# A change to a kernel

A Trainium2 kernel in raw Bass. Each change is traced through the code before it is run; then its result is given, and at the end why.

## The inputs

From the reference program:

~~~python
kernel_name = 'mk_adj_preln_d1_adj_r2_8a8af9'
_drawn_inputs = setup_inputs
def setup_inputs(seed: int=0):
    np.random.seed(seed)
    _w = jnp.asarray
    def _rec_inputs():
        import jax
        import jax.numpy as jnp
        _gk = jax.random.key(seed)
        x = -0.000929 + 1 * jax.random.normal(jax.random.fold_in(_gk, 1), (4096, 128), jnp.float32)
        _w = (1.0 + jnp.arange(4096, dtype=jnp.float32)) ** (-0.5)
        _w = _w / _w.mean()
        _pij = jnp.clip(0.00390625 * _w[:, None] * _w[None, :], 0.0, 1.0)
        _a = jax.random.uniform(jax.random.fold_in(_gk, 2), (4096, 4096)) < _pij
        _af = _a.astype(jnp.float32)
        _af = _af * jax.random.uniform(jax.random.fold_in(_gk, 3), (4096, 4096), jnp.float32, 0.05, 1)
        adj = _af
        return (x, adj)
    x, adj = _rec_inputs()
    def _L0_gnn_setup():
        import jax, jax.numpy as jnp
        import numpy as np
        N = 4096
        F_IN = 128
        F_OUT = 128
        ALPHA = 0.2
        NEG_INF = -9000000000000000.0
        def _signed_adj(key, n, p=0.002):
            r = jax.random.uniform(key, (n, n), dtype=jnp.float32)
            return jnp.where(r < p, 1.0, jnp.where(r > 1.0 - p, -1.0, 0.0)).astype(jnp.float32)
        key = jax.random.key(seed)
        k_h, k_na, k_ea, k_w, k_a = jax.random.split(key, 5)
        h = jax.random.normal(k_h, (N, F_IN), dtype=jnp.float32)
        node_adj = _signed_adj(k_na, N)
        edge_adj = _signed_adj(k_ea, N)
        lim_w = 1.414 * np.sqrt(6.0 / (F_IN + F_OUT))
        W = jax.random.uniform(k_w, (F_IN, F_OUT), dtype=jnp.float32, minval=-lim_w, maxval=lim_w)
        lim_a = 1.414 * np.sqrt(6.0 / (2 * F_OUT + 1))
        a = jax.random.uniform(k_a, (2 * F_OUT, 1), dtype=jnp.float32, minval=-lim_a, maxval=lim_a)
        return {'h': h, 'node_adj': node_adj, 'edge_adj': edge_adj, 'W': W, 'a': a}
    _L0_gnn_all = _L0_gnn_setup()
    _L0_gnn_in = {k: v for k, v in _L0_gnn_all.items() if k in ('W', 'a')}
    del _L0_gnn_all
    return {'x': x, 'adj': adj, 'L0_gnn_W': _L0_gnn_in['W'], 'L0_gnn_a': _L0_gnn_in['a']}
def setup_inputs(seed=0):
    import zlib
    import numpy as np
    out = dict(_drawn_inputs(seed))
    spreads = {}
    factors = {}
    for name, (base, spread) in spreads.items():
        noise = np.random.default_rng([zlib.crc32(name.encode()), seed]).standard_normal(out[name].shape)
        drawn = base * np.exp(spread * noise) if base else spread * noise
        out[name] = jnp.asarray(drawn.astype(out[name].dtype))
    for name, factor in factors.items():
        out[name] = (out[name] * factor).astype(out[name].dtype)
    return out
~~~

## The kernel

This version passes the check below. Parts that the changes do not touch are left out, as marked.

~~~python
import numpy as np
import concourse.bass as bass
from concourse import mybir
from contextlib import ExitStack
P = 128
FP32 = mybir.dt.float32
FP32R = mybir.dt.float32r
BF16 = mybir.dt.bfloat16
INT32 = mybir.dt.int32
ALU = mybir.AluOpType
ACT = mybir.ActivationFunctionType
AX = mybir.AxisListType
EPS = 1e-5
# ... lines 14 to 66 stand in the diff
    class S:
        x_sb = sb("x_sb", [P, T, F])
        hw = sb("hw", [P, T, F])
        uv = sb("uv", [P, T, 2])
        ident = sb("ident", [P, P])
        ones = sb("ones", [P, P])
        flag = sb("flag", [P, 1], INT32)
    return S
def main_path(nc, S, x, adj, W, a, out):
# ... lines 76 to 85 stand in the diff
    x_sb, hw, uv, ident, ones = S.x_sb, S.hw, S.uv, S.ident, S.ones
    with ExitStack() as ctx:
        def sb(name, shape, dt=FP32):
            return ctx.enter_context(nc.sbuf_tensor(name, shape, dt))
        def sem(name):
            return ctx.enter_context(nc.semaphore(name))
        W_aug = sb("W_aug", [P, F + 2])
        W_T = sb("W_T", [P, F])
        a_sb = sb("a_sb", [P, 2])
        stats = sb("stats", [P, T, 6])
        mv = sb("mv", [P, T, 2])
        var_eps = sb("var_eps", [P, T])
        std = sb("std", [P, T])
        rstd0 = sb("rstd0", [P, T])
        newton = sb("newton", [P, T])
# ... lines 101 to 131 stand in the diff
        const_ready = sem("const_ready")
        wT_done = sem("wT_done")
        wT_copied = sem("wT_copied")
# ... lines 135 to 140 left out
        hT_copied = sem("hT_copied")
        hw_done = sem("hw_done")
        hw_copied = sem("hw_copied")
# ... lines 144 to 188 stand in the diff
            nc.gpsimd.memset(ones[:, :], 1.0).then_inc(const_ready, 1)
# ... lines 190 to 216 stand in the diff
        @block.scalar
        def _(act):
            act.dma_start(W_aug[:, 0:F], W[:, :]).then_inc(w_loaded, 16)
            for c in range(2):
                act.dma_start(a_sb[:, c:c + 1], a[c * F:(c + 1) * F, :]).then_inc(w_loaded, 16)
            act.wait_ge(wT_done, 1)
            nc.scalar.activation(W_T[:, :], ps[:, 0, 0:F], ACT.Copy).then_inc(wT_copied, 1)
            act.wait_ge(wa_done, 1)
            nc.scalar.activation(W_aug[:, F:F + 2], ps[:, 1, 0:2], ACT.Copy).then_inc(wa_copied, 1)
            act.wait_ge(var_ready, 1)
            nc.scalar.activation(std[:, :], var_eps[:, :], ACT.Sqrt).then_inc(std_ready, 1)
            for g in range(NG):
                act.wait_ge(hT_done, g + 1)
# ... lines 230 to 278 stand in the diff
            nc.tensor.matmul(ps[:, 1, 0:2], W_T[:, :], a_sb[:, :], start=True, stop=True).then_inc(wa_done, 1)
            pe.wait_ge(wa_copied, 1)
            def project(g):
# ... lines 282 to 284 left out
                for k in range(GRP):
                    b = 4 + 2 * (g % 2) + k // 2
                    o = 256 * (k % 2)
                    mm = nc.tensor.matmul(ps[:, b, o:o + F + 2], hT[:, g % 2, k * P:(k + 1) * P], W_aug[:, :],
                                          start=True, stop=True)
                mm.then_inc(hw_done, 1)
            for g in range(NG):
                pe.wait_ge(xn_ready, g + 1)
# ... lines 293 to 369 stand in the diff
            def link(ins, step=None):
                if step is None:
                    steps[0] += 1
# ... lines 373 to 380 stand in the diff
                for t in range(g * XG, (g + 1) * XG):
                    last = nc.vector.bn_stats(stats[:, t, :], x_sb[:, t, :])
            link(last)
            for t in range(T):
                last = nc.vector.bn_aggr(mv[:, t, :], stats[:, t, :])
            link(last)
            nc.vector.tensor_scalar(var_eps[:, :], mv[:, :, 1], EPS, None, ALU.add).then_inc(var_ready, 1)
            v.wait_ge(std_ready, 1)
            link(nc.vector.reciprocal(rstd0[:, :], std[:, :]))
            link(nc.vector.tensor_tensor(newton[:, :], rstd0[:, :], rstd0[:, :], ALU.mult))
            link(nc.vector.tensor_tensor(newton[:, :], newton[:, :], var_eps[:, :], ALU.mult))
            link(nc.vector.tensor_scalar(newton[:, :], newton[:, :], -0.5, 1.5, ALU.mult, ALU.add))
# ... lines 393 to 399 stand in the diff
                v.wait_ge(hw_done, g + 1)
                b = 4 + 2 * (g % 2)
                src = ps[:, b:b + 2, :].rearrange("p b (h c) -> p (b h) c", h=2)
                nc.vector.tensor_copy(hw[:, g * GRP:(g + 1) * GRP, :], src[:, :, 0:F])
                nc.vector.tensor_copy(uv[:, g * GRP:(g + 1) * GRP, :], src[:, :, F:F + 2]).then_inc(hw_copied, 1)
            v.wait_ge(hw_copied, NG)
            rest = uv[:, :, 0]
            for k in range(3):
                part = cols[:, :, U_COLS.start + k]
                copied = nc.vector.tensor_copy(part, rest)
                if k < 2:
                    link(copied)
                    link(nc.vector.tensor_tensor(u_rest[:, k, :], rest, part, ALU.subtract))
# ... lines 413 to 516 stand in the diff
            link(nc.vector.tensor_reduce(verdict[:, 0:1], check[:, 0, :], AX.X, ALU.max))
            nc.vector.tensor_tensor(verdict[:, 2:3], verdict[:, 0:1], verdict[:, 1:2], ALU.max).then_inc(row_bad, 1)
            v.wait_ge(all_bad, 1)
            link(nc.vector.tensor_copy(S.flag[:, :], verdict[:, 3:4]))
def general_path(nc, S, adj, out):
    N = adj.shape[0]
    T, F = S.hw.shape[1], S.hw.shape[2]
    BIG = 2.0 ** 53
    GRP = 4
    NG = T // GRP
    hw, uv, x_sb, ident, ones = S.hw, S.uv, S.x_sb, S.ident, S.ones
    out_rows = out.rearrange("(t p) f -> p t f", p=P)
    adj_rows = adj.rearrange("(t p) n -> p t n", p=P)
    with ExitStack() as ctx:
        def sb(name, shape, dt=FP32):
            return ctx.enter_context(nc.sbuf_tensor(name, shape, dt))
        def sem(name):
            return ctx.enter_context(nc.semaphore(name))
        bcast = sb("bcast", [P, 2, N])
        row = sb("row", [P, N])
# ... lines 537 to 546 left out
        gps = ctx.enter_context(nc.psum_tensor("gps", [P, 8, 512], FP32))
# ... lines 548 to 565 left out
        def _(sp):
            with sp.If(flagged(sp)):
                with sp.Fori(0, T) as i:
                    sp.wait_ge(g_rowused, i + 1)
                    sp.dma_start(row[:, :], adj_rows[:, bass.ds(i, 1), :].rearrange("p a n -> p (a n)")).then_inc(g_row, 16)
                with sp.Fori(0, T) as i:
                    sp.wait_ge(g_rowused, i + 1 + T)
                    sp.dma_start(row[:, :], adj_rows[:, bass.ds(i, 1), :].rearrange("p a n -> p (a n)")).then_inc(g_row, 16)
                    sp.wait_ge(g_out, i + 1)
                    sp.dma_start(out_rows[:, bass.ds(i, 1), :], out_t[:, :].rearrange("p (a f) -> p a f", a=1)).then_inc(g_stored, 16)
                sp.wait_ge(g_stored, 16 * T)
        @block.scalar
        def _(act):
            with act.If(flagged(act)):
                with act.Fori(0, T) as i:
                    act.wait_ge(g_t, i + 1)
                    nc.scalar.activation(prob[:, :], t1[:, :], ACT.Exp, bias=stat[:, 1:2], scale=-BIG,
                                         accum_out=stat[:, 2:3]).then_inc(g_p, 1)
# ... lines 584 to 588 left out
        def _(pe):
            with pe.If(flagged(pe)):
                for r in range(2):
                    with pe.Fori(0, T) as i:
                        pe.wait_ge(g_diag, i + 1 + r * T)
                        for c in range(2):
                            mm = nc.tensor.matmul(gps[:, c, 0:P], ones[:, :], diag[:, c, :], start=True, stop=True)
                        mm.then_inc(g_bc, 1)
                with pe.Fori(0, T) as i:
                    pe.wait_ge(g_q, i + 1)
                    for g in range(NG):
                        if g >= 4:
                            pe.wait_ge(g_qTc, i * NG + g - 3)
                        for k in range(GRP):
                            b = g * GRP + k
                            tr = nc.tensor.transpose(gps[:, g % 4, k * P:(k + 1) * P], t2[:, b * P:(b + 1) * P], ident[:, :])
# ... lines 605 to 662 left out
def build(nc, x, adj, W, a, out):
    N, F = x.shape
    with ExitStack() as ctx:
        S = shared_tensors(nc, ctx, N // P, F)
# ... lines 667 to 669 left out
def kernel(**inputs):
# ... lines 671 to 674 left out
    for name in _INS:
        arr = np.ascontiguousarray(inputs[name])
        arrays[f"in_{name}"] = arr
        args.append(nc.dram_tensor(f"in_{name}", arr.shape, mybir.dt.from_np(arr.dtype), kind="ExternalInput").ap())
# ... lines 679 to 682 left out
~~~

## The check

Each version is built for the chip and then run in the instruction-level simulator with its race detector on. The run must end, and the outputs must be finite and agree with the reference within bounds. A version can fail by a data race, a semaphore race, a deadlock, NaN or inf, wrong values, a read of memory that it has not written, or a refusal by the build. The simulator fills memory that was never written with NaN and refuses most reads of bytes that still belong to an earlier tile. The race detector takes semaphore waits and drains, with what follows from them, as order. Queue order serves between TensorE's matmuls and transposes, except in the row-tile case below; on another engine it does not order a compute instruction's write after an earlier compute instruction's read, whatever the distance. It also counts as data races, when nothing orders them, two engines on one PSUM bank and 32-partition quadrant, reads included; two matmuls from different row tiles of one tiling mode into one bank and quadrant; and two Pool instructions in which different Q7 cores both read or both write the same 16 partitions, the cores being counted from each operand's start partition. A wait on an engine's compute instruction covers its earlier compute instructions. Most reads of SBUF or PSUM bytes last written under another tensor's name are refused, padding included.

## Change 1, to the kernel above

~~~diff
--- before.py
+++ after.py
@@ -14,53 +14,57 @@
 ALPHA = 0.2
 Z_LOW, Z_HIGH = 1e-18, 1e30
 SCORE_HIGH = 70.0
-CB = 8
+QT, CB = 4, 2
+LOADED, MASKS, TRANSPOSED, EVACUATED, RESULTS = 12, 4, 2, 4, 2
+AHEAD = 2
+OUTPUT_AFTER = 6
 F_COLS, U_COLS, ONE_COL, N_COLS = slice(0, 3), slice(3, 6), 6, 7
-class Group:
-    def __init__(self, phase, q0, pairs, low, blocks):
-        self.phase, self.q0, self.pairs, self.low = phase, q0, pairs, low
-        self.first = 0 if phase == 1 else low // CB
-        self.C = blocks // CB - self.first
-        self.gaps = {}
-        self.positions = [(h, self.first + c) for h in range(2) for c in range(self.C)]
-    def product(self, c):
-        return self.phase == 2 or c < self.low // CB
-    def transposed_slot(self, pos):
-        return pos % 3
-    def evacuated_slot(self, pos):
-        return pos % {4: 4, 3: 3, 2: 4, 1: 2}[self.C]
-    def act_masks(self):
-        if self.phase == 1:
-            return [p for p, (h, c) in enumerate(self.positions) if self.product(c)]
-        return [p for p in range(2 * self.C) if p % 2 == 0]
+MASKED, PRODUCT, OUTPUT = "masked", "product", "output"
+class Item:
+    def __init__(self, kind, visit, columns=None, pos=None):
+        self.kind, self.visit, self.columns, self.pos = kind, visit, columns, pos
+class Visit:
+    def __init__(self, number, phase, q, columns, known):
+        self.number, self.phase, self.q = number, phase, q
+        if phase == 2:
+            self.items = [Item(PRODUCT, self, c) for c in range(known, columns)]
+        else:
+            newest = QT // CB
+            masked = [Item(MASKED, self, c) for c in range(known, columns)]
+            old = [Item(PRODUCT, self, c) for c in range(max(known - newest, 0))]
+            key = lambda items, shift: [((k + shift) / len(items), it) for k, it in enumerate(items)]
+            mixed = sorted(key(masked, 0.0) + key(old, 0.5), key=lambda e: e[0])
+            self.items = [it for _, it in mixed] + [Item(PRODUCT, self, c) for c in range(max(known - newest, 0), known)]
+        for pos, it in enumerate(self.items):
+            it.pos = pos
+        self.chunks = len(self.items)
+        products = [it for it in self.items if it.kind == PRODUCT]
+        self.first_product, self.last_product = (products[0], products[-1]) if products else (None, None)
 def schedule(T):
-    blocks = T
-    bounds = [(0, 5, 0), (5, 4, 8), (9, 4, 16), (13, 3, 24)]
-    groups = [Group(phase, q0, pairs, low, blocks) for phase in (1, 2) for q0, pairs, low in bounds]
-    n = tile = masks = pair = 0
-    loads = [0] * (2 * blocks // CB)
-    for g in groups:
-        g.n0, g.tile0, g.masks0, g.pair0, g.loads0 = n, tile, masks, pair, list(loads)
-        n += g.pairs * 2 * g.C
-        tile += 2 * g.pairs
-        masks += g.pairs * len(g.act_masks())
-        pair += g.pairs
-        for s in range(2 * g.C):
-            loads[s] += g.pairs
-    for name, slot_of, far in (("load_gap", lambda g, p: p, 8), ("transposed_gap", Group.transposed_slot, 3),
-                               ("evacuated_gap", Group.evacuated_slot, 4)):
-        last = {}
-        for g in groups:
-            gaps = [far] * (2 * g.C)
-            for i in range(g.pairs):
-                for p in range(2 * g.C):
-                    n = g.n0 + i * 2 * g.C + p
-                    s = slot_of(g, p)
-                    if s in last:
-                        gaps[p] = min(gaps[p], n - last[s])
-                    last[s] = n
-            g.gaps[name] = gaps
-    return groups
+    quads, per_quad, columns = T // QT, QT // CB, T // CB
+    order = [(1, q) for q in range(quads)] + [(2, 0)] + [(2, q) for q in range(quads - 1, 0, -1)]
+    visits = [Visit(v, phase, q, columns, q * per_quad) for v, (phase, q) in enumerate(order)]
+    items, outputs, chunks = [], [], 0
+    for visit in visits:
+        for it in visit.items:
+            items.append(it)
+            chunks += 1
+            if outputs and chunks == outputs[0][0]:
+                items.append(Item(OUTPUT, outputs.pop(0)[1]))
+        visit.chunks_done = chunks
+        if visit.phase == 2:
+            outputs.append((chunks + OUTPUT_AFTER, visit))
+    items += [Item(OUTPUT, visit) for _, visit in outputs]
+    chunk = mask = product = outputs_done = 0
+    for n, it in enumerate(items):
+        it.n, it.chunk, it.mask, it.product = n, chunk, mask, product
+        if it.kind == OUTPUT:
+            it.number = outputs_done
+            outputs_done += 1
+        chunk += it.kind != OUTPUT
+        mask += it.kind == MASKED
+        product += it.kind == PRODUCT
+    return visits, items
 def shared_tensors(nc, ctx, T, F):
     def sb(name, shape, dt=FP32):
         return ctx.enter_context(nc.sbuf_tensor(name, shape, dt))
@@ -76,10 +80,12 @@
     N, F = x.shape
     T = N // P
     CW = CB * P
+    QW = QT * P
+    CHUNK = CB * QW
     GRP = 4
     NG = T // GRP
     XG = 8
-    groups = schedule(T)
+    visits, items = schedule(T)
     x_rows = x.rearrange("(t p) f -> p t f", p=P)
     out_rows = out.rearrange("(t p) f -> p t f", p=P)
     adj_rows = adj.rearrange("(t p) n -> p t n", p=P)
@@ -101,31 +107,38 @@
         rstd = sb("rstd", [P, T])
         hT = sb("hT", [P, 2, GRP * P])
         u_rest = sb("u_rest", [P, 2, T])
-        loaded_rows = sb("loaded_rows", [P, 2 * T // CB, CW])
-        high = sb("high", [P, 4, CW], FP32R)
-        low = sb("low", [P, 4, CW], FP32R)
-        mask = sb("mask", [P, 4, CW], BF16)
-        scratch = sb("scratch", [P, 2, CW], BF16)
+        ident_bf = sb("ident_bf", [P, P], BF16)
+        loaded_rows = sb("loaded_rows", [P, LOADED, CHUNK])
+        row_mask = sb("row_mask", [P, MASKS, CHUNK], BF16)
+        high = sb("high", [P, EVACUATED, CHUNK], FP32R)
+        low = sb("low", [P, EVACUATED, CHUNK], FP32R)
+        mask = sb("mask", [P, EVACUATED, CHUNK], BF16)
+        unused = sb("unused", [P, 2, CHUNK], BF16)
         G_high = sb("G_high", [P, T, F], FP32R)
         G_low = sb("G_low", [P, T, F], FP32R)
         cols = sb("cols", [P, T, N_COLS + 1], BF16)
-        G_pair = sb("G_pair", [P, 2, F])
-        f_pair = sb("f_pair", [P, 2])
-        f_rest = sb("f_rest", [P, 2, 2])
-        f_parts = sb("f_parts", [P, 2, 3], BF16)
-        acc = sb("acc", [P, T, F])
+        G_quad = sb("G_quad", [P, QT, F])
+        f_quad = sb("f_quad", [P, QT])
+        f_rest = sb("f_rest", [P, 2, QT])
+        f_parts = sb("f_parts", [P, QT, 3], BF16)
+        product_T = sb("product_T", [P, T * P])
+        xn = product_T[:, :].rearrange("p (t f) -> p t f", f=F)
+        out_rows_sb = sb("out_rows_sb", [P, 2, QT, F])
         sums = sb("sums", [P, T, N_COLS + 1])
         e_plus = sb("e_plus", [P, T])
         Z = sb("Z", [P, T])
-        joined = sb("joined", [P, 2, F])
-        small = sb("small", [P, 8])
-        least = sb("least", [P, 2 * T // CB])
-        least_loaded = sb("least_loaded", [P, 2 * T // CB])
+        Z_held = sb("Z_held", [P, T])
+        Z_inverse = sb("Z_inverse", [P, T])
+        small = sb("small", [P, QT])
+        Z_parts = sb("Z_parts", [P, QT, 3])
+        least = sb("least", [P, T // QT * T // CB])
+        first_max = sb("first_max", [P, 1])
         shift = sb("shift", [P, 1])
-        scores = sb("scores", [P, 2])
+        scores = sb("scores", [P, QT])
         check = sb("check", [P, 4, T])
         verdict = sb("verdict", [P, 4])
         ps = ctx.enter_context(nc.psum_tensor("ps", [P, 8, 512], FP32))
+        PRODUCT_BANK, SUMS_BANK = 2 * TRANSPOSED, 2 * TRANSPOSED + RESULTS
         x_loaded = [sem(f"x_loaded{g}") for g in range(T // XG)]
         w_loaded = sem("w_loaded")
         ident_zero = sem("ident_zero")
@@ -144,45 +157,55 @@
         u_ready = sem("u_ready")
         dve_step = sem("dve_step")
         pool_step = sem("pool_step")
-        chunk_loaded = [sem(f"chunk_loaded{s}") for s in range(2 * T // CB)]
+        chunk_loaded = [sem(f"chunk_loaded{s}") for s in range(LOADED)]
+        row_masked = sem("row_masked")
         transposed = sem("transposed")
         first_read = sem("first_read")
         act_masked = sem("act_masked")
         evacuated = sem("evacuated")
         multiplied = sem("multiplied")
-        tile_posted = sem("tile_posted")
+        visit_posted = sem("visit_posted")
+        first_max_ready = sem("first_max_ready")
         shift_ready = sem("shift_ready")
         scores_ready = sem("scores_ready")
         f_ready = sem("f_ready")
         G_high_ready = sem("G_high_ready")
-        G_pair_ready = sem("G_pair_ready")
+        G_quad_ready = sem("G_quad_ready")
         cols_ready = sem("cols_ready")
         G_ready = sem("G_ready")
         row_bad = sem("row_bad")
+        inverse_ready = sem("inverse_ready")
+        out_transposed = sem("out_transposed")
+        out_ready = sem("out_ready")
         all_bad = sem("all_bad")
-        stored = sem("stored")
-        FREE_LOADED, FREE_EVACUATED, FREE_SUMS, FREE_PAIR = 8, 4, 2, 1
+        stored = [sem(f"stored{s}") for s in range(2)]
+        FREE_QUAD = 1
         block = ctx.enter_context(nc.Block())
-        def pair_loop(engine, g, body, start=0):
-            if g.pairs - start == 1:
-                body(start)
-            elif g.pairs > start:
-                with engine.Fori(start, g.pairs) as i:
-                    body(i)
         @block.sync
         def _(sp):
             for k in range(T // XG):
                 sp.dma_start(x_sb[:, k * XG:(k + 1) * XG, :],
                              x_rows[:, k * XG:(k + 1) * XG, :]).then_inc(x_loaded[k], 16)
-            for g in groups:
-                def body(i):
-                    for pos, (h, c) in enumerate(g.positions):
-                        n = g.n0 + i * 2 * g.C + pos
-                        sp.wait_ge(evacuated, n - g.gaps["load_gap"][pos] + 1 + FREE_LOADED)
-                        sp.dma_start(loaded_rows[:, pos, :].rearrange("p (a n) -> p a n", a=1),
-                                     adj_rows[:, bass.ds((g.q0 + i) * 2 + h, 1), c * CW:(c + 1) * CW])\
-                            .then_inc(chunk_loaded[pos], 16)
-                pair_loop(sp, g, body)
+            def store(it):
+                sp.wait_ge(out_ready, it.number + 1)
+                rows = slice(it.visit.q * QT, (it.visit.q + 1) * QT)
+                sp.dma_start(out_rows[:, rows, :], out_rows_sb[:, it.number % 2, :, :])\
+                    .then_inc(stored[it.number % 2], 16)
+            chunks = [it for it in items if it.kind != OUTPUT]
+            outputs = [it for it in items if it.kind == OUTPUT]
+            for it in chunks:
+                s = it.chunk % LOADED
+                while it.chunk >= LOADED and outputs and outputs[0].n < chunks[it.chunk - LOADED].n:
+                    store(outputs.pop(0))
+                if it.chunk >= LOADED:
+                    sp.wait_ge(evacuated, chunks[it.chunk - LOADED].n + 1)
+                sp.dma_start(loaded_rows[:, s, :].rearrange("p (t n) -> p t n", t=QT),
+                             adj_rows[:, it.visit.q * QT:(it.visit.q + 1) * QT,
+                                      it.columns * CW:(it.columns + 1) * CW]).then_inc(chunk_loaded[s], 16)
+            for it in outputs:
+                store(it)
+            for s in range(2):
+                sp.wait_ge(stored[s], 16 * (T // QT // 2))
         @block.gpsimd
         def _(pool):
             nc.gpsimd.memset(ident[:, :], 0.0).then_inc(ident_zero, 1)
@@ -190,27 +213,29 @@
             pool.wait_ge(ident_zero, 1)
             nc.gpsimd.affine_select(out=ident[:, :], in_=ident[:, :], compare_op=ALU.not_equal, fill=1.0,
                                     base=0, pattern=[[-1, P]], channel_multiplier=1).then_inc(const_ready, 1)
-            pool.wait_ge(tile_posted, 1 + FREE_SUMS)
-            nc.gpsimd.partition_all_reduce(shift[:, 0:1], e_plus[:, 0:1], P, bass.bass_isa.ReduceOp.max)\
+            pool.wait_ge(const_ready, 2)
+            nc.gpsimd.tensor_copy(ident_bf[:, :], ident[:, :]).then_inc(const_ready, 1)
+            pool.wait_ge(first_max_ready, 1)
+            nc.gpsimd.partition_all_reduce(shift[:, :], first_max[:, :], P, bass.bass_isa.ReduceOp.max)\
                 .then_inc(shift_ready, 1)
-            nc.gpsimd.memset(f_rest[:, :, :], 0.0).then_inc(cols_ready, FREE_PAIR)
-            with pool.Fori(0, T // 2) as q:
+            nc.gpsimd.memset(f_rest[:, :, :], 0.0).then_inc(G_ready, FREE_QUAD)
+            with pool.Fori(0, T // QT) as q:
                 steps = 5 * q
                 pool.wait_ge(f_ready, q + 1)
-                pool.wait_ge(G_ready, q + FREE_PAIR)
-                nc.gpsimd.tensor_tensor(G_pair[:, :, :], hw[:, bass.ds(q * 2, 2), :],
-                                        f_pair[:, :].unsqueeze(2).to_broadcast([P, 2, F]), ALU.mult)\
-                    .then_inc(G_pair_ready, 1)
-                rest = f_pair[:, :]
+                pool.wait_ge(G_ready, q + FREE_QUAD)
+                nc.gpsimd.tensor_tensor(G_quad[:, :, :], hw[:, bass.ds(q * QT, QT), :],
+                                        f_quad[:, :].unsqueeze(2).to_broadcast([P, QT, F]), ALU.mult)\
+                    .then_inc(G_quad_ready, 1)
+                rest = f_quad[:, :]
                 for k in range(3):
-                    nc.gpsimd.tensor_tensor(f_parts[:, :, k], rest, ones[:, 0:2], ALU.mult).then_inc(pool_step, 1)
+                    nc.gpsimd.tensor_tensor(f_parts[:, :, k], rest, ones[:, 0:QT], ALU.mult).then_inc(pool_step, 1)
                     pool.wait_ge(pool_step, steps + 2 * k + 1)
                     if k < 2:
                         nc.gpsimd.tensor_tensor(f_rest[:, k, :], rest, f_parts[:, :, k], ALU.subtract)\
                             .then_inc(pool_step, 1)
                         pool.wait_ge(pool_step, steps + 2 * k + 2)
                         rest = f_rest[:, k, :]
-                nc.gpsimd.tensor_copy(cols[:, bass.ds(q * 2, 2), F_COLS], f_parts[:, :, :]).then_inc(cols_ready, 1)
+                nc.gpsimd.tensor_copy(cols[:, bass.ds(q * QT, QT), F_COLS], f_parts[:, :, :]).then_inc(cols_ready, 1)
             pool.wait_ge(row_bad, 1)
             nc.gpsimd.partition_all_reduce(verdict[:, 3:4], verdict[:, 2:3], P, bass.bass_isa.ReduceOp.max)\
                 .then_inc(all_bad, 1)
@@ -230,49 +255,34 @@
                 if g >= 2:
                     act.wait_ge(hw_done, g - 1)
                 nc.scalar.activation(hT[:, g % 2, :], ps[:, 2 + g % 2, :], ACT.Relu).then_inc(hT_copied, 1)
-            def pair(g, i, prev):
-                for pos, (h, c) in enumerate(g.positions):
-                    n = g.n0 + i * 2 * g.C + pos
-                    t = g.transposed_slot(pos)
-                    s = g.evacuated_slot(pos)
-                    src = ps[:, 2 * t:2 * t + 2, :].rearrange("p b n -> p (b n)")
-                    act.wait_ge(transposed, n + 1)
-                    act.wait_ge(multiplied, n - g.gaps["evacuated_gap"][pos] + 1 + FREE_EVACUATED)
-                    if not g.product(c):
-                        nc.scalar.activation(mask[:, s, :], src, ACT.Sign).then_inc(first_read, 1)
-                    else:
-                        nc.scalar.activation(high[:, s, :], src, ACT.Copy).then_inc(first_read, 1)
-                        if pos in g.act_masks():
-                            act.wait_ge(first_read, n + 1)
-                            nc.scalar.activation(mask[:, s, :], high[:, s, :].bitcast(FP32), ACT.Sign)\
-                                .then_inc(act_masked, 1)
-                    if pos == 2 and prev is not None and prev.phase == 1:
-                        q = g.pair0 + i - 1
-                        act.wait_ge(scores_ready, q + 1)
-                        act.wait_ge(cols_ready, q + FREE_PAIR)
-                        nc.scalar.activation(f_pair[:, :], scores[:, :], ACT.Exp).then_inc(f_ready, 1)
-                        act.wait_ge(f_ready, q + 1)
-                        for k in range(2):
-                            done = nc.scalar.activation(G_high[:, bass.ds(q * 2 + k, 1), :],
-                                                        hw[:, bass.ds(q * 2 + k, 1), :], ACT.Copy,
-                                                        scale=f_pair[:, k:k + 1])
-                        done.then_inc(G_high_ready, 1)
-                    if pos == min(2, 2 * g.C - 1) and prev is not None and prev.phase == 2:
-                        store(g.pair0 + i - 1)
-            def store(q):
-                act.wait_ge(tile_posted, 2 * q + 2 + FREE_SUMS)
-                t = 2 * q - T
-                act.dma_start(out_rows[:, bass.ds(t, 2), :], acc[:, bass.ds(t, 2), :]).then_inc(stored, 16)
-            prev = None
-            for g in groups:
-                pair(g, 0, prev)
-                pair_loop(act, g, lambda i: pair(g, i, g), start=1)
-                prev = g
-            store(T - 1)
-            act.wait_ge(stored, 16 * (T // 2))
+            for it in items:
+                t = it.n % TRANSPOSED
+                s = it.chunk % EVACUATED
+                if it.kind != OUTPUT:
+                    act.wait_ge(transposed, it.n + 1)
+                    if it.chunk >= EVACUATED:
+                        act.wait_ge(multiplied, it.chunk - EVACUATED + 1)
+                if it.kind == MASKED:
+                    nc.scalar.activation(mask[:, s, :], ps[:, 2 * t, :].bitcast(BF16), ACT.Copy).then_inc(first_read, 1)
+                elif it.kind == PRODUCT:
+                    nc.scalar.activation(high[:, s, :], ps[:, 2 * t:2 * t + 2, :].rearrange("p b n -> p (b n)"),
+                                         ACT.Copy).then_inc(first_read, 1)
+                    act.wait_ge(first_read, it.chunk + 1)
+                    nc.scalar.activation(mask[:, s, :], high[:, s, :].bitcast(FP32), ACT.Sign).then_inc(act_masked, 1)
+                v = it.visit.number - 1
+                if it.pos == min(3, it.visit.chunks - 1) and v >= 0 and visits[v].phase == 1:
+                    act.wait_ge(scores_ready, v + 1)
+                    if v >= 1:
+                        act.wait_ge(cols_ready, v)
+                    nc.scalar.activation(f_quad[:, :], scores[:, :], ACT.Exp).then_inc(f_ready, 1)
+                    act.wait_ge(f_ready, v + 1)
+                    for k in range(QT):
+                        done = nc.scalar.activation(G_high[:, v * QT + k, :], hw[:, v * QT + k, :], ACT.Copy,
+                                                    scale=f_quad[:, k:k + 1])
+                    done.then_inc(G_high_ready, 1)
         @block.tensor
         def _(pe):
-            pe.wait_ge(const_ready, 2)
+            pe.wait_ge(const_ready, 3)
             pe.wait_ge(w_loaded, 48)
             nc.tensor.transpose(ps[:, 0, 0:F], W_aug[:, 0:F], ident[:, :]).then_inc(wT_done, 1)
             pe.wait_ge(wT_copied, 1)
@@ -293,77 +303,80 @@
                 if g >= 2:
                     pe.wait_ge(hT_copied, g - 1)
                 for k in range(GRP):
-                    tr = nc.tensor.transpose(ps[:, 2 + g % 2, k * P:(k + 1) * P], acc[:, g * GRP + k, :], ident[:, :])
+                    tr = nc.tensor.transpose(ps[:, 2 + g % 2, k * P:(k + 1) * P], xn[:, g * GRP + k, :], ident[:, :])
                 tr.then_inc(hT_done, 1)
                 if g >= 1:
                     project(g - 1)
             project(NG - 1)
             pe.wait_ge(hw_copied, NG)
             pe.wait_ge(u_ready, 1)
-            def transpose_chunk(n, pos, slot, gap, loads):
-                pe.wait_ge(chunk_loaded[pos], 16 * loads)
-                pe.wait_ge(evacuated, n - gap + 1 + FREE_LOADED)
-                for k in range(CB):
-                    tr = nc.tensor.transpose(ps[:, 2 * slot + k // 4, (k % 4) * P:(k % 4 + 1) * P],
-                                             loaded_rows[:, pos, k * P:(k + 1) * P], ident[:, :])
+            def transpose(it):
+                t = it.n % TRANSPOSED
+                if it.kind == PRODUCT:
+                    pe.wait_ge(chunk_loaded[it.chunk % LOADED], 16 * (it.chunk // LOADED + 1))
+                elif it.kind == MASKED:
+                    pe.wait_ge(row_masked, it.mask + 1)
+                else:
+                    pe.wait_ge(visit_posted, it.visit.number + 1)
+                if it.n >= TRANSPOSED:
+                    last = items[it.n - TRANSPOSED]
+                    pe.wait_ge(evacuated, last.n + 1)
+                    if last.kind != OUTPUT:
+                        pe.wait_ge(first_read, last.chunk + 1)
+                if it.kind == OUTPUT:
+                    for k in range(QT):
+                        row = it.visit.q * QT + k
+                        tr = nc.tensor.transpose(ps[:, 2 * t, k * P:(k + 1) * P], product_T[:, row * P:(row + 1) * P],
+                                                 ident[:, :])
+                else:
+                    for j in range(CB):
+                        for k in range(QT):
+                            at = slice(k * CW + j * P, k * CW + (j + 1) * P)
+                            to = j * QW + k * P
+                            if it.kind == PRODUCT:
+                                tr = nc.tensor.transpose(ps[:, 2 * t + to // 512, to % 512:to % 512 + P],
+                                                         loaded_rows[:, it.chunk % LOADED, at], ident[:, :])
+                            else:
+                                tr = nc.tensor.transpose(ps[:, 2 * t, :].bitcast(BF16)[:, to:to + P],
+                                                         row_mask[:, it.mask % MASKS, at], ident_bf[:, :])
                 tr.then_inc(transposed, 1)
-            def multiply_chunk(g, i, pos):
-                h, c = g.positions[pos]
-                n = g.n0 + i * 2 * g.C + pos
-                s = g.evacuated_slot(pos)
-                first, last = c == g.first, pos in (g.C - 1, 2 * g.C - 1)
-                if first:
-                    pe.wait_ge(tile_posted, g.tile0 + 2 * i + h + 1)
-                if not g.product(c):
-                    pe.wait_ge(first_read, n + 1)
+            def multiply(it):
+                visit = it.visit
+                c, s, r = it.columns, it.chunk % EVACUATED, visit.number % RESULTS
+                if it.pos == 0 and visit.number >= RESULTS:
+                    pe.wait_ge(visit_posted, visit.number - RESULTS + 1)
+                if it.kind == MASKED:
+                    pe.wait_ge(first_read, it.chunk + 1)
                 else:
-                    pe.wait_ge(evacuated, n + 1 + FREE_LOADED)
-                    if pos in g.act_masks():
-                        k = g.act_masks().index(pos)
-                        pe.wait_ge(act_masked, g.masks0 + i * len(g.act_masks()) + k + 1)
-                    pe.wait_ge(G_ready, CB // 2 * (c + 1) + FREE_PAIR)
-                    pe.wait_ge(cols_ready, CB // 2 * (c + 1) + FREE_PAIR)
-                parts = []
-                if g.product(c):
-                    for k in range(CB):
-                        for left, right in ((high, G_high), (high, G_low), (low, G_high)):
-                            parts.append((ps[:, 6 + h, 0:F], left[:, s, k * P:(k + 1) * P], right[:, c * CB + k, :]))
-                if g.phase == 2:
+                    pe.wait_ge(evacuated, it.n + 1)
+                    pe.wait_ge(G_ready, c * CB // QT + 1 + FREE_QUAD)
+                    for j in range(CB):
+                        at = slice(j * QW, (j + 1) * QW)
+                        b = c * CB + j
+                        for m, (left, right) in enumerate(((G_high, high), (G_low, high), (G_high, low))):
+                            nc.tensor.matmul(ps[:, PRODUCT_BANK + r, :], left[:, b, :], right[:, s, at],
+                                             start=it is visit.first_product and j == 0 and m == 0,
+                                             stop=it is visit.last_product and j == CB - 1 and m == 2)
+                    pe.wait_ge(cols_ready, c * CB // QT + 1)
+                    pe.wait_ge(act_masked, it.product + 1)
+                if visit.phase == 2:
                     used = F_COLS
                 else:
-                    used = slice(0 if g.product(c) else U_COLS.start, N_COLS)
-                for k in range(CB):
-                    parts.append((ps[:, 6 + h, F + used.start:F + used.stop], mask[:, s, k * P:(k + 1) * P],
-                                  cols[:, c * CB + k, used]))
-                for j, (sums_out, left, right) in enumerate(parts):
-                    mm = nc.tensor.matmul(sums_out, left, right, start=first and j == 0,
-                                          stop=last and j == len(parts) - 1, skip_group_check=True)
+                    used = slice(0 if it.kind == PRODUCT else U_COLS.start, N_COLS)
+                for j in range(CB):
+                    for k in range(QT):
+                        at = slice(j * QW + k * P, j * QW + (k + 1) * P)
+                        mm = nc.tensor.matmul(ps[:, SUMS_BANK + r, k * 8 + used.start:k * 8 + used.stop], mask[:, s, at],
+                                              cols[:, c * CB + j, used], start=it.pos == 0 and j == 0 and k == 0,
+                                              stop=it.pos == visit.chunks - 1 and j == CB - 1, skip_group_check=True)
                 mm.then_inc(multiplied, 1)
-            multiplied_start = nc.tensor.matmul(ps[:, 0, 0:1], ident[:, :], ident[:, 0:1], start=True, stop=True)
-            multiplied_start.then_inc(multiplied, FREE_EVACUATED)
-            g = groups[0]
-            for pos in range(2):
-                transpose_chunk(pos, pos, pos, g.gaps["transposed_gap"][pos], 1)
-            for k, g in enumerate(groups):
-                after = groups[k + 1] if k + 1 < len(groups) else g
-                width = 2 * g.C
-                def body(i, ahead=True):
-                    for pos in range(width):
-                        p = pos + 2
-                        if p < width:
-                            transpose_chunk(g.n0 + i * width + p, p, g.transposed_slot(p), g.gaps["transposed_gap"][p],
-                                            g.loads0[p] + i + 1)
-                        elif ahead:
-                            p -= width
-                            transpose_chunk(g.n0 + (i + 1) * width + p, p, g.transposed_slot(p),
-                                            min(g.gaps["transposed_gap"][p], after.gaps["transposed_gap"][p]), g.loads0[p] + i + 2)
-                        multiply_chunk(g, i, pos)
-                if k + 1 < len(groups):
-                    pair_loop(pe, g, body)
-                else:
-                    with pe.Fori(0, g.pairs - 1) as i:
-                        body(i)
-                    body(g.pairs - 1, ahead=False)
+            for it in items[:AHEAD]:
+                transpose(it)
+            for it in items:
+                if it.n + AHEAD < len(items):
+                    transpose(items[it.n + AHEAD])
+                if it.kind != OUTPUT:
+                    multiply(it)
         @block.vector
         def _(v):
             steps = [0]
@@ -373,8 +386,6 @@
                     step = steps[0]
                 ins.then_inc(dve_step, 1)
                 v.wait_ge(dve_step, step)
-            nc.vector.memset(least[:, :], 0.0).then_inc(evacuated, FREE_LOADED)
-            nc.vector.memset(least_loaded[:, :], 0.0)
             nc.vector.memset(cols[:, :, ONE_COL], 1.0)
             for g in range(T // XG):
                 v.wait_ge(x_loaded[g], 16)
@@ -393,7 +404,7 @@
             link(nc.vector.tensor_tensor(rstd[:, :], rstd0[:, :], newton[:, :], ALU.mult))
             for g in range(NG):
                 for t in range(g * GRP, (g + 1) * GRP):
-                    last = nc.vector.tensor_scalar(acc[:, t, :], x_sb[:, t, :], mv[:, t, 0:1], rstd[:, t:t + 1],
+                    last = nc.vector.tensor_scalar(xn[:, t, :], x_sb[:, t, :], mv[:, t, 0:1], rstd[:, t:t + 1],
                                                    ALU.subtract, ALU.mult)
                 last.then_inc(xn_ready, 1)
             for g in range(NG):
@@ -413,104 +424,94 @@
                     rest = u_rest[:, k, :]
                 else:
                     copied.then_inc(u_ready, 1)
-            nc.vector.memset(small[:, 0:1], 0.0).then_inc(tile_posted, FREE_SUMS)
-            nc.vector.memset(small[:, 1:2], 0.0).then_inc(G_ready, FREE_PAIR)
-            step0 = steps[0]
-            def post(g, i, h):
-                tile = g.tile0 + 2 * i + h
-                bank = 6 + h
-                last_chunk = g.n0 + i * 2 * g.C + (h + 1) * g.C
-                v.wait_ge(multiplied, last_chunk + FREE_EVACUATED)
-                if g.phase == 1:
-                    step = step0 + tile
-                    t = bass.ds(tile, 1)
-                    used = slice(0 if g.low else U_COLS.start, N_COLS)
-                    if g.low:
-                        nc.vector.tensor_copy(acc[:, t, :], ps[:, bank:bank + 1, 0:F])
-                    nc.vector.tensor_copy(sums[:, t, used], ps[:, bank:bank + 1, F + used.start:F + used.stop])
-                    link(nc.vector.tensor_reduce(small[:, h:h + 1], ps[:, bank, F + U_COLS.start:F + U_COLS.stop],
-                                                 AX.X, ALU.add), step + 1)
-                    nc.vector.scalar_tensor_tensor(e_plus[:, t], small[:, h:h + 1], ALPHA, small[:, h:h + 1],
-                                                   ALU.mult, ALU.max).then_inc(tile_posted, 1)
+            def post(visit):
+                q, r = visit.q, visit.number % RESULTS
+                rows = slice(q * QT, (q + 1) * QT)
+                mask_sums = ps[:, SUMS_BANK + r, 0:8 * QT].rearrange("p (k c) -> p k c", c=8)
+                product = ps[:, PRODUCT_BANK + r, :]
+                all_T = product_T[:, q * QW:(q + 1) * QW]
+                v.wait_ge(multiplied, visit.chunks_done)
+                if visit.phase == 1:
+                    link(nc.vector.tensor_reduce(small[:, :], mask_sums[:, :, U_COLS], AX.X, ALU.add))
+                    link(nc.vector.scalar_tensor_tensor(e_plus[:, rows], small[:, :], ALPHA, small[:, :],
+                                                        ALU.mult, ALU.max))
+                    if visit.number == 0:
+                        nc.vector.reduce_max(first_max[:, :], e_plus[:, rows], AX.X).then_inc(first_max_ready, 1)
+                        v.wait_ge(shift_ready, 1)
+                    else:
+                        v.wait_ge(f_ready, visit.number)
+                    nc.vector.tensor_scalar(scores[:, :], e_plus[:, rows], shift[:, 0:1], SCORE_HIGH,
+                                            ALU.subtract, ALU.min).then_inc(scores_ready, 1)
+                    if q:
+                        nc.vector.tensor_copy(all_T, product)
+                    used = slice(0 if q else U_COLS.start, N_COLS)
+                    nc.vector.tensor_copy(sums[:, rows, used], mask_sums[:, :, used]).then_inc(visit_posted, 1)
                 else:
-                    row = tile - T
-                    step = step0 + T + 4 * row
-                    t = bass.ds(row, 1)
-                    f_sums = ps[:, bank:bank + 1, F + F_COLS.start:F + F_COLS.stop]
-                    parts = small[:, 4:7].unsqueeze(1)
-                    if g.low:
-                        link(nc.vector.tensor_tensor(parts, f_sums, sums[:, t, F_COLS], ALU.add), step + 1)
+                    if q:
+                        nc.vector.tensor_tensor(all_T, product, all_T, ALU.add)
+                        link(nc.vector.tensor_tensor(Z_parts[:, :, :], mask_sums[:, :, F_COLS],
+                                                     sums[:, rows, F_COLS], ALU.add))
                     else:
-                        link(nc.vector.tensor_copy(parts, f_sums), step + 1)
-                    link(nc.vector.tensor_reduce(Z[:, t], small[:, 4:7], AX.X, ALU.add), step + 2)
-                    link(nc.vector.tensor_scalar(small[:, 2:3], Z[:, t], Z_LOW, None, ALU.max), step + 3)
-                    source = ps[:, bank:bank + 1, 0:F]
-                    if g.low:
-                        nc.vector.tensor_tensor(joined[:, h:h + 1, :], source, acc[:, t, :], ALU.add)
-                        source = joined[:, h:h + 1, :]
-                    link(nc.vector.reciprocal(small[:, 3:4], small[:, 2:3]), step + 4)
-                    nc.vector.scalar_tensor_tensor(acc[:, t, :].rearrange("p a f -> p (a f)"),
-                                                   source.rearrange("p a f -> p (a f)"), small[:, 3:4],
-                                                   x_sb[:, t, :].rearrange("p a f -> p (a f)"),
-                                                   ALU.mult, ALU.add).then_inc(tile_posted, 1)
-            def relative_scores(q):
-                v.wait_ge(tile_posted, 2 * q + 2 + FREE_SUMS)
-                v.wait_ge(shift_ready, 1)
-                v.wait_ge(G_ready, q + FREE_PAIR)
-                nc.vector.tensor_scalar(scores[:, :], e_plus[:, bass.ds(q * 2, 2)], shift[:, 0:1], SCORE_HIGH,
-                                        ALU.subtract, ALU.min).then_inc(scores_ready, 1)
-            def pair(g, i, prev):
-                for pos, (h, c) in enumerate(g.positions):
-                    n = g.n0 + i * 2 * g.C + pos
-                    t = g.transposed_slot(pos)
-                    s = g.evacuated_slot(pos)
-                    src = ps[:, 2 * t:2 * t + 2, :].rearrange("p b n -> p (b n)")
-                    v.wait_ge(first_read, n + 1)
-                    if not g.product(c):
-                        v.wait_ge(evacuated, n + FREE_LOADED - 1)
-                        nc.vector.tensor_scalar(scratch[:, pos % 2, :], src, 1.0, least[:, pos:pos + 1], ALU.mult, ALU.min,
-                                                accum_out=least[:, pos:pos + 1]).then_inc(evacuated, 1)
-                    else:
-                        if g.phase == 1:
-                            v.wait_ge(evacuated, n + FREE_LOADED - 1)
-                            nc.vector.tensor_scalar(scratch[:, pos % 2, :], loaded_rows[:, pos, :], 1.0,
-                                                    least_loaded[:, pos:pos + 1], ALU.mult, ALU.min,
-                                                    accum_out=least_loaded[:, pos:pos + 1])
-                        elif pos not in g.act_masks():
-                            nc.vector.tensor_scalar(mask[:, s, :], high[:, s, :].bitcast(FP32), 0.0, None, ALU.is_gt)
-                        nc.vector.tensor_tensor(low[:, s, :], src, high[:, s, :].bitcast(FP32), ALU.subtract)\
-                            .then_inc(evacuated, 1)
-                    if pos == 0 and prev is not None:
-                        post_of(prev, g, i)
-                        if prev.phase == 1:
-                            relative_scores(g.pair0 + i - 1)
-                    if pos == 4 and prev is not None and prev.phase == 1:
-                        q = g.pair0 + i - 1
-                        v.wait_ge(G_pair_ready, q + 1)
-                        v.wait_ge(G_high_ready, q + 1)
-                        nc.vector.tensor_tensor(G_low[:, bass.ds(q * 2, 2), :], G_pair[:, :, :],
-                                                G_high[:, bass.ds(q * 2, 2), :].bitcast(FP32),
-                                                ALU.subtract).then_inc(G_ready, 1)
-                    if pos == g.C:
-                        post(g, i, 0)
-            def post_of(prev, g, i):
-                if prev is g:
-                    post(g, i - 1, 1)
-                else:
-                    post(prev, prev.pairs - 1, 1)
-            prev = None
-            for g in groups:
-                pair(g, 0, prev)
-                pair_loop(v, g, lambda i: pair(g, i, g), start=1)
-                prev = g
-            post(g, g.pairs - 1, 1)
-            steps[0] = step0 + T + 4 * T
-            everything = least_loaded[:, :]
-            nc.vector.tensor_tensor(everything, least[:, :], least_loaded[:, :], ALU.min)
+                        nc.vector.tensor_copy(all_T, product)
+                        link(nc.vector.tensor_copy(Z_parts[:, :, :], mask_sums[:, :, F_COLS]))
+                    link(nc.vector.tensor_reduce(Z[:, rows], Z_parts[:, :, :], AX.X, ALU.add))
+                    link(nc.vector.tensor_scalar(Z_held[:, rows], Z[:, rows], Z_LOW, None, ALU.max))
+                    nc.vector.reciprocal(Z_inverse[:, rows], Z_held[:, rows]).then_inc(visit_posted, 1)
+            def mask_rows(it):
+                v.wait_ge(chunk_loaded[it.chunk % LOADED], 16 * (it.chunk // LOADED + 1))
+                if it.mask >= MASKS:
+                    v.wait_ge(transposed, masked[it.mask - MASKS].n + 1)
+                nc.vector.tensor_scalar(row_mask[:, it.mask % MASKS, :], loaded_rows[:, it.chunk % LOADED, :],
+                                        0.0, None, ALU.is_gt).then_inc(row_masked, 1)
+            def finish(it):
+                s, t = it.chunk % EVACUATED, it.n % TRANSPOSED
+                if it.kind == OUTPUT:
+                    v.wait_ge(transposed, it.n + 1)
+                    v.wait_ge(visit_posted, it.visit.number + 1)
+                    if it.number >= 2:
+                        v.wait_ge(stored[it.number % 2], 16 * (it.number // 2))
+                    for k in range(QT):
+                        row = it.visit.q * QT + k
+                        done = nc.vector.scalar_tensor_tensor(
+                            out_rows_sb[:, it.number % 2, k, :], ps[:, 2 * t, k * P:(k + 1) * P],
+                            Z_inverse[:, row:row + 1], x_sb[:, row, :], ALU.mult, ALU.add)
+                    done.then_inc(out_ready, 1)
+                    v.wait_ge(out_ready, it.number + 1)
+                    done = nc.vector.memset(small[:, 0:1], 0.0)
+                if it.visit.phase == 1:
+                    if it.kind == PRODUCT:
+                        v.wait_ge(chunk_loaded[it.chunk % LOADED], 16 * (it.chunk // LOADED + 1))
+                    if it.n >= 2:
+                        v.wait_ge(evacuated, it.n - 1)
+                    done = nc.vector.tensor_scalar(unused[:, it.n % 2, :], loaded_rows[:, it.chunk % LOADED, :], 1.0, 0.0,
+                                                   ALU.mult, ALU.min, accum_out=least[:, it.chunk:it.chunk + 1])
+                if it.kind == PRODUCT:
+                    v.wait_ge(first_read, it.chunk + 1)
+                    done = nc.vector.tensor_tensor(low[:, s, :], ps[:, 2 * t:2 * t + 2, :].rearrange("p b n -> p (b n)"),
+                                                   high[:, s, :].bitcast(FP32), ALU.subtract)
+                done.then_inc(evacuated, 1)
+            masked = [it for it in items if it.kind == MASKED]
+            for it in masked[:AHEAD]:
+                mask_rows(it)
+            for it in items:
+                if it.n + AHEAD < len(items) and items[it.n + AHEAD].kind == MASKED:
+                    mask_rows(items[it.n + AHEAD])
+                finish(it)
+                before = it.visit.number - 1
+                if it.pos == 1 and before >= 0:
+                    post(visits[before])
+                if it.pos == min(5, it.visit.chunks - 1) and before >= 0 and visits[before].phase == 1:
+                    rows = slice(before * QT, (before + 1) * QT)
+                    v.wait_ge(G_quad_ready, before + 1)
+                    v.wait_ge(G_high_ready, before + 1)
+                    nc.vector.tensor_tensor(G_low[:, rows, :], G_quad[:, :, :], G_high[:, rows, :].bitcast(FP32),
+                                            ALU.subtract).then_inc(G_ready, 1)
+                if it.n == len(items) - 2:
+                    post(visits[-1])
             link(nc.vector.tensor_scalar(check[:, 0, :], Z[:, :], Z_LOW, None, ALU.is_ge))
             nc.vector.tensor_scalar(check[:, 1, :], Z[:, :], Z_HIGH, None, ALU.is_le)
             nc.vector.tensor_scalar(check[:, 2, :], sums[:, :, ONE_COL], 0.0, None, ALU.is_gt)
-            link(nc.vector.tensor_reduce(verdict[:, 0:1], everything, AX.X, ALU.min))
+            link(nc.vector.tensor_reduce(verdict[:, 0:1], least[:, :], AX.X, ALU.min))
             nc.vector.tensor_scalar(verdict[:, 1:2], verdict[:, 0:1], 0.0, None, ALU.is_lt)
             link(nc.vector.tensor_tensor(check[:, 3, :], check[:, 0, :], check[:, 1, :], ALU.mult))
             link(nc.vector.tensor_tensor(check[:, 0, :], check[:, 2, :], check[:, 3, :], ALU.is_gt))
~~~

### Trace

1. The diff, hunk by hunk.
 - Constants and classes: `Group` is replaced by `Item`/`Visit`; `schedule` returns `visits, items`.
 - `main_path` head: `QW`, `CHUNK`.
 - Buffers: new `loaded_rows` (12 slots), `row_mask`, `unused`, `product_T` (viewed as `xn`), `out_rows_sb`, `ident_bf`. PSUM banks 0-3 serve transposes, 4-5 products, 6-7 sums.
 - Semaphores: `visit_posted`, `row_masked`, `first_max_ready`, `out_ready`, two `stored`.
 - Sync: chunk loads with interleaved stores.
 - Pool: `ident_bf`, `first_max`, quads instead of pairs.
 - ACT: one flat loop over `items`.
 - PE: `transpose(it)` two items ahead, then `multiply(it)`.
 - DVE: `post`, `mask_rows`, `finish`, a flat loop and final checks.

2. Sizes. T=32, so there are 8 quads, 16 columns, QW=512 and CHUNK=1024. Seven tensors of 16384 B make 114688. `loaded_rows` adds 49152, `row_mask` and `mask` 16384, `hT`, `unused` and `out_rows_sb` 12288, and `G_quad` 2048: 194560. The small tensors add about 7.7 KB, giving about 202.3 KB against about 208 KiB usable by the Trainium skill's SBUF page. That fits, with about 10 KB spare.

3. Schedule by hand. `order` has 8 + 1 + 7 = 16 visits, numbered 0 to 15. In phase 1, visit q has 16-2q masked items and 2q products, so 16 each and 128 chunks in total. `T // QT * T // CB` is 8*32//2 = 128, so `least` has one column per phase 1 chunk and each is written. Phase 2 visits take 16, 2, 4, 6, 8, 10, 12, 14 chunks, 72 in all, for a total of 200.

4. Where do OUTPUT items fall? Phase 2 visits end at chunk counts 144, 146, 150, 156, 164, 174, 186, 200. Adding 6 gives due counts 150, 152, 156, 162, 170, 180, 192, 206. The first seven are met inside the loop. The last is not, since chunks stop at 200, so `items += [Item(OUTPUT, visit) for _, visit in outputs]` appends it directly after the last chunk. There are 208 items: n=205 is chunk 198, n=206 is chunk 199 and n=207 is the OUTPUT of visit 15.

5. First trips on PE. Items 0 and 1 are masked and wait `row_masked` 1 and 2. DVE issues both before its loop through `for it in masked[:AHEAD]`. The outputs go to banks 0 and 2 viewed as bf16; 1024 bf16 elements fill one 2 KiB bank. Input and output dtypes match, runs are even and aligned, and ACT may read bf16 from PSUM. At n=0 item 2 waits `evacuated` 1 and `first_read` 1, both reachable from item 0 without a multiply. This closes.

6. Accumulation bits. In the sums bank `start` is set only at pos 0, j=0, k=0. The other columns then find clear bits and overwrite, the first idiom of the Trainium skill's PSUM page. F columns of visit 0 are never written, and `used = slice(0 if q else U_COLS.start, N_COLS)` keeps them from being read. In phase 1 with q>0 the products write them. The product bank starts at `first_product` and covers all 512 columns.

7. Middle trip, visit 1 in phase 1. ACT computes `f_quad` at pos 3 after `scores_ready` 1, posted by DVE at pos 1. DVE writes `G_low` at pos 5. The newest products sit at pos 14 and 15 and wait `G_ready` 2, which is the Pool memset's increment plus this one. Is `f_quad` overwritten while ACT's earlier scales still read it? The next `scores_ready` is issued by DVE after its `G_high_ready` wait, so order exists. `G_quad` is held by `pool.wait_ge(G_ready, q + FREE_QUAD)`.

8. Same-engine DVE hazards. `unused` alternates by n%2 behind `v.wait_ge(evacuated, it.n - 1)`. `small` is read only by a linked instruction; the OUTPUT memsets of `small[:, 0:1]` are separated by evacuated → PE → `transposed` → DVE. `product_T` as `xn` is read by PE before any `multiplied`, for which `post` waits. These close.

9. Middle OUTPUT, visit 8. Its item follows chunk count 150, at n=150. PE transposes it at n=148 and waits `visit_posted` 9. DVE posts visit 8 at pos 1 of visit 9, the chunk with index 145, after `multiplied` 144. PE has multiplied 144 chunks well before n=148, so this is satisfiable. The gap of six chunks leaves room for the two-item lead.

10. Last OUTPUT, which lacks that gap. The PE loop is `if it.n + AHEAD < len(items): transpose(items[it.n + AHEAD])`, then `multiply(it)`. At n=205, 207 < 208, so PE runs `transpose(items[207])` before `multiply(205)`. That call executes `pe.wait_ge(visit_posted, it.visit.number + 1)`, which is `visit_posted` >= 16.

11. Who supplies the sixteenth increment? Each `post` adds exactly one: the `sums` copy in phase 1 or the `Z_inverse` reciprocal in phase 2. Visits 0 to 14 give 15. Visit 15 is posted only by `if it.n == len(items) - 2: post(visits[-1])`, at n=206, and that `post` starts with `v.wait_ge(multiplied, visit.chunks_done)`, 200.

12. What is `multiplied` then? `multiply` adds one per chunk. Before n=205 PE has finished chunks 0 to 197, so it stands at 198. Chunks 198 and 199 are multiplied at n=205 and n=206, both behind the blocked wait in PE's in-order stream. PE needs DVE's post and the post needs PE's two multiplies. Does anything else raise either semaphore? The old seeds of `multiplied` and `tile_posted` were removed, and no other increment of `multiplied` or `visit_posted` is printed. The cycle has no exit.

13. Remaining places. Sync stores outputs only up to a chunk earlier than the reused slot, so loads do not add an earlier cycle. After the hang it waits for `out_ready` 8 and never gets it. ACT finishes its item 206, since transposes 205 and 206 were issued earlier and `multiplied` 196 is reached.

14. Forecast. No race, unwritten read or illegal operand was found on the way. The PE wait for `visit_posted` 16 at n=205, against DVE's wait for `multiplied` 200, is certain on every schedule, so the version is expected to hang near the very end.

Verdict before the run: it deadlocks (chance of passing: 3 in 100).

### Result

The version deadlocked.

~~~text
DeadlockException: Deadlock detected!
simulate(): machine quiescent with 11 timeline(s) still parked — deadlock:
  Core 0: PE waits for DVE, DVE waits for PE.
  The program has branches, so an instruction said to be still to come may never run.
  Core 0: PE is stuck at I-6746 (EventSemaphore, just before kernel.py:329): visit_posted (Sem139) is 15 and must be >= 16. DVE I-7944 (Reciprocal, kernel.py:459) would add 1, but comes 4 instructions after I-7937, where DVE is stuck.
  Core 0: DVE is stuck at I-7937 (TensorTensor, kernel.py:451): multiplied (Sem138) is 198 and must be >= 200. PE I-6768 (Matmult, kernel.py:369) would add 1, but comes 20 instructions after I-6746, where PE is stuck; 1 more instruction would add to it.
  Core 0: ACT is stuck at I-7977 (EventSemaphore, just before kernel.py:565): barrier_Pool_Activation_PE_DVE_SP_release (Sem97) is 0 and must be >= 1. PL I-7986 (EventSemaphore) would add 4, but comes 4 instructions after I-525, where PL is stuck; 1 more instruction would add to it
~~~

## Trying a fix

Steps 10 to 12 found this fault: PE stands at `visit_posted` 15 of 16 before multiplying chunks 198 and 199, while DVE stands at `multiplied` 198 of 200 in `post(visits[-1])`. The last OUTPUT transpose must follow both multiplies; the seven earlier outputs keep their lead.

~~~diff
--- before.py
+++ after.py
@@ -374,8 +374,9 @@
                 transpose(it)
             for it in items:
-                if it.n + AHEAD < len(items):
+                if it.n + AHEAD < len(items) - 1:
                     transpose(items[it.n + AHEAD])
                 if it.kind != OUTPUT:
                     multiply(it)
+            transpose(items[-1])
         @block.vector
         def _(v):
~~~

PE now raises `multiplied` to 200 before asking for `visit_posted` 16, so DVE can post visit 15. All 208 transposes are still issued once and in order, and item 206 still has its transpose at n=204. Bank reuse keeps its waits on item 205, and no space is added. The remaining risk is a race or wrong value that the hang hid in the last output, the final checks or the stores. Chance of passing: 85 in 100.

The patched version passed the check.

The run confirms that the last transpose, issued after both multiplies, ends the hang, and that no race or wrong value stood behind it in the check; the patched version was not run on a chip. The patch cures the fault. It gives up only the two-item lead of item 207, a lead that could not work because that transpose needs both multiplies. Every wait stays, as do the leads of the other seven outputs.

## Why change 1 failed

The deciding rule comes from the code: an in-order stream cannot wait on something that needs its own later instructions. Before the change the last trip was peeled as `body(g.pairs - 1, ahead=False)`, so PE looked ahead to nothing past that trip, and the transposes of that loop read only loaded rows, never a result that DVE had posted.

A chip would be harmed too: nothing else raises either semaphore, and the Trainium skill's hang page lists unsatisfiable semaphore waits as a cause of kernel hangs.

The trace in hindsight. The forecast of a deadlock was right, and steps 10 to 12 decided it: the result bears out their counts and names PE and DVE as the pair. The schedule recounts to 200 chunks, 208 items and due counts 150 to 206, and the buffer sum in step 2 to 194560 bytes before the small tensors. Step 13 on ACT agrees with the message, which has ACT at a closing barrier. The patched version settles the doubts closed in steps 5 to 9 as far as the check goes: the transposes through bf16 banks, the shared sums bank, and the `f_quad` and `small` reuse are left as they were by the repair.

To carry over. When an in-order stream issues work several items ahead, test the end of the list: an item placed there without its usual delay may wait on a result that needs the stream's own work, still queued behind that wait.
